# A change to a kernel

A Trainium2 kernel in raw Bass. Each change is traced through the code before it is run; then its result is given, and at the end why.

## The inputs

From the reference program:

~~~python
kernel_name = 'mk_early_fusion_d2_tok_img512_r4_1bf166'
~~~

The reference program's inputs, by name, type and shape:

~~~text
x: float32 [32, 3, 96, 96]
txt: float32 [32, 77, 128]
L0_tok_W_main: float32 [64, 768]
L0_tok_b_main: float32 [64]
L0_tok_W_sx: float32 [16, 768]
L0_tok_b_sx: float32 [16]
L0_tok_W_sy: float32 [16, 768]
L0_tok_b_sy: float32 [16]
L0_tok_ln_g: float32 [128]
L0_tok_ln_b: float32 [128]
L0_attn_qkv1_w: float32 [128, 384]
L0_attn_qkv2_w: float32 [128, 384]
L0_attn_proj_w: float32 [128, 128]
L0_attn_conv1_w: float32 [16, 6]
L0_attn_conv1_b: float32 [16]
L0_attn_conv2_w: float32 [4, 16]
L0_attn_conv2_b: float32 [4]
L0_attn_chain_logit: float32 []
L0_ffn_Wg: float32 [128, 8]
L0_ffn_W1: float32 [8, 128, 256]
L0_ffn_b1: float32 [8, 256]
L0_ffn_W2: float32 [8, 256, 128]
L0_ffn_b2: float32 [8, 128]
L1_attn_Wq: float32 [128, 128]
L1_attn_bq: float32 [128]
L1_attn_Wk: float32 [128, 128]
L1_attn_bk: float32 [128]
L1_attn_Wv: float32 [128, 128]
L1_attn_bv: float32 [128]
L1_attn_Wo: float32 [128, 128]
L1_attn_bo: float32 [128]
L1_attn_rel_k: float32 [137, 16]
L1_attn_rel_v: float32 [137, 16]
L1_ffn_router_w: float32 [128, 8]
L1_ffn_router_b: float32 [8]
L1_ffn_Wi: float32 [8, 128, 512]
L1_ffn_Wh: float32 [8, 128, 512]
L1_ffn_b: float32 [8, 512]
L1_ffn_Wo: float32 [8, 128, 128]
L1_ffn_bo: float32 [8, 128]
~~~

## The kernel

This version passes the check below. Parts that the changes do not touch are left out, as marked.

~~~python
from contextlib import ExitStack, contextmanager
import numpy as np
import concourse.bass as bass
from concourse import mybir
F32 = mybir.dt.float32
F16 = mybir.dt.float16
ALU = mybir.AluOpType
ACT = mybir.ActivationFunctionType
AX_X = mybir.AxisListType.X
B = 32
NT = 36
TX = 77
N = NT + TX
D = 128
H = 8
DK = D // H
# ... lines 17 to 20 left out
    def __init__(self, engine, sem, loop=0, per=0):
        self.engine, self.sem, self.base, self.per, self.n = engine, sem, loop * per, per, 0
# ... lines 23 to 141 left out
def norm_and_turn(nc, name, h, hT, ps, ident, eps, hn=None):
    with Phase(nc, name) as ph:
# ... lines 144 to 148 left out
        with ph.block() as block:
# ... lines 150 to 164 left out
            def _(act):
                act.wait_ge(var_ready, 1)
                act.activation(t["std"][:], t["var"][:], ACT.Sqrt, bias=eps[0:N]).then_inc(std_ready, 1)
                for k in range(B // 4):
                    act.wait_ge(turned, k + 1)
                    act.activation(hT[:, 4 * k:4 * k + 4, :], ps[:, k, 0:4 * N].rearrange("p (b n) -> p b n", n=N),
                                   ACT.Copy).then_inc(moved, 1)
# ... lines 172 to 175 left out
def after(engine, sem, count):
    if count > 0:
        engine.wait_ge(sem, count)
def logic_attention(nc, h, hT, ps, ident, dram):
# ... lines 180 to 184 left out
    PV, FIRST = N + DK, 6
    CA, CB, GA, X, Y = 0, 2, 4, 6, 7
    SCORED = (1, 3, 4, 6)
    maps = nc.dram_tensor("la_maps", (SAVED, N, C, W), F32, kind="Internal").ap()
    with Phase(nc, "la") as ph:
# ... lines 190 to 195 left out
        b1, b2, w_chain = sb("b1", [128, 1]), sb("b2", [128, 1]), sb("w_chain", [N, 1])
# ... lines 197 to 200 left out
        P, PT = sb("P", [N, 2, 2, H, PV]), sb("PT", [N, 2, W])
        S, ST = sb("S", [N, 4, 2, W]), sb("ST", [N, 2, W])
# ... lines 203 to 208 left out
        T, ych, yT = sb("T", [N, D]), sb("ych", [128, 4, N]), sb("yT", [128, N])
        top, total, inv = sb("top", [N, 2, H]), sb("total", [N, 2 * H]), sb("inv", [N, 2 * H])
        mix_top, mix_total, mix_inv = sb("mix_top", [N, H]), sb("mix_total", [N, H]), sb("mix_inv", [N, H])
        names = ("consts_in zeroed act_setup dve_setup qk_made qk_ready S_made half_made S_out ST_out top_ready shifted "
                 "conv_made hid_ready gate_made opened_ready PT_made PT1_out PT2_out V_made V_ready prod_made tail_made ln_ready tail_logged "
                 "T_ready chain_made ych_step ych_ready ET_made ET_ready base_made y_step yT_ready out_made added "
# ... lines 215 to 226 left out
        def ok(b):
            return 0 <= b < B
# ... lines 229 to 232 left out
        def banks(bank, parts=N):
# ... lines 234 to 238 left out
        def scored():
            return ps[0:N, X:X + 2, 0:HALF].rearrange("p k (s m) -> p k s m", s=4)
# ... lines 241 to 244 left out
        with ph.block() as block:
            @block.sync
            def _(sp):
                for tile, name in loads:
                    sp.dma_start(tile[:], dram[name]).then_inc(s["consts_in"], 16)
                sp.dma_start(w_chain[:], dram["la_chain"].partition_broadcast(N)).then_inc(s["consts_in"], 16)
# ... lines 251 to 269 left out
                        for hf in range(2):
                            x = slice(hf * HALF, (hf + 1) * HALF)
                            if g < G:
                                sp.dma_start(gate[g:G * R:G, :, x], opened[hf:128:2, pair % 2, i, :])\
                                  .then_inc(gates_in[pair % 2], 16)
                            else:
                                sp.dma_start(gate[G * R:N, :, x], opened[hf:8:2, pair % 2, i, :])\
                                  .then_inc(gates_in[pair % 2], 16)
                for p in range(-3, B):
                    n, f, z = p + 1, p + 2, p + 3
                    if ok(n):
                        sp.wait_ge(S_saved[n % 2], 64 * (n // 2 + 1))
                        sp.wait_ge(ln_saved[n % 2], 64 * (n // 2 + 1))
                        maps_in(n, 0)
                        last_row_in(n)
                        for g in range(1, 4):
                            maps_in(n, g)
                    if ok(p):
                        gates_out(p, 0)
                    if ok(n):
                        maps_in(n, 4)
                        maps_in(n, 5)
                    if ok(p):
                        gates_out(p, 1)
                    if ok(z):
                        sp.wait_ge(s["ST_out"], 2 * z + 2)
                        save(z, 2, ST[:], S_saved)
                    if ok(n):
                        maps_in(n, 6)
                    if ok(p):
                        gates_out(p, 2)
                    if ok(z):
                        sp.wait_ge(s["S_out"], 2 * z + 2)
                        save(z, 0, S[:, z % 4], S_saved)
                    if ok(p):
                        gates_out(p, 3)
                    if ok(f):
                        sp.wait_ge(s["ln_ready"], 2 * f + 1)
                        save(f, 4, Cr[:, f % 3:f % 3 + 1], ln_saved)
                        sp.wait_ge(s["ln_ready"], 2 * f + 2)
                        sp.wait_ge(s["tail_logged"], f + 1)
                        save(f, 5, Cl[:].unsqueeze(1), ln_saved)
            @block.gpsimd
            def _(pool):
                pool.memset(pairs[:], 0.0).then_inc(s["zeroed"], 1)
                pool.memset(left[:], 0.0).then_inc(s["zeroed"], 1)
                for p in PERIODS:
                    m, c, f, z = p - 1, p, p + 2, p + 3
                    if ok(f):
                        pool.wait_ge(s["inv_ready"], f + 1)
                        for i in range(2):
                            x = P[:, f % 2, i, :, 0:N]
                            pool.tensor_tensor(x, x, per_head(inv[:, i * H:(i + 1) * H]), ALU.mult).then_inc(s["P_ready"], 1)
                    if ok(c):
                        after(pool, s["soft_ready"], c)
                        pool.tensor_tensor(diff[:], S[:, c % 4, 1], S[:, c % 4, 0], ALU.subtract).then_inc(s["diff_ready"], 1)
                    if ok(m):
                        pool.wait_ge(s["mix_step"], 5 * m + 3)
                        pool.tensor_tensor(soft[:], soft[:], Cr[:, m % 3], ALU.add).then_inc(s["two_terms"], 1)
                    if ok(z):
                        for i in range(2):
                            pool.wait_ge(s["top_ready"], 2 * z + i + 1)
                            if i == 0:
                                after(pool, s["tail_made"], z - 1)
                            pool.tensor_tensor(P[:, z % 2, i, :, 0:N], by_head(S[:, z % 4, i]), per_head(top[:, i]),
                                               ALU.subtract).then_inc(s["shifted"], 1)
                    if ok(m):
                        pool.wait_ge(s["E_inv"], m + 1)
                        x = by_head(mix[:, m % 2])
                        pool.tensor_tensor(x, x, per_head(mix_inv[:]), ALU.mult).then_inc(s["E_ready"], 1)
            @block.tensor
            def _(pe):
                def conv(c, g):
                    slot = (G * c + g) % RING
                    if g == G:
                        pe.wait_ge(left_in[c % 2], 16 * (c // 2 + 1))
                    else:
                        pe.wait_ge(ring[slot], 16 * ((G * c + g) // RING + 1))
                    for i in range(4 if g < G else 1):
                        u = 2 * g + i // 2
# ... lines 350 to 356 stand in the diff
                        for hf in range(2):
                            x = slice(hf * HALF, (hf + 1) * HALF)
                            mm = pe.matmul(ps[64 * hf:64 * hf + 64, CA + i, 0:HALF], w1[rows].rearrange("p r o -> p (r o)"),
                                           left[:, c % 2, x] if g == G else pairs[rows, slot, x], start=True, stop=True)
                        if i % 2 or g == G:
                            mm.then_inc(s["conv_made"], 1)
                def gates(c, g):
                    if g % 2 == 0:
                        after(pe, s["opened_ready"], PAIRS * c + g // 2)
                    if g == 0:
                        after(pe, s["ET_ready"], c - 2)
                        after(pe, s["qk_ready"], min(c + 4, B))
                    pe.wait_ge(s["hid_ready"], UNITS * c + (2 * g + 2 if g < G else UNITS))
                    for i in range(4 if g < G else 1):
                        mm = pe.matmul(ps[32 * i:32 * i + 32, GA + g % 2, 0:HALF], w2[:].rearrange("p r c k -> p (r c k)"),
                                       hid[:, (2 * g + i // 2) % 4, i % 2, :], start=True, stop=True)
                    mm.then_inc(s["gate_made"], 1)
                def score(z, i, part):
                    if part == 0:
                        if i == 0:
                            pe.wait_ge(s["qk_ready"], z + 1)
                            after(pe, s["ych_ready"], z - 1)
                            after(pe, s["added"], z - 5)
                        elif i < 3:
                            pe.wait_ge(s["ST_out"], 2 * z + i)
                        else:
                            pe.wait_ge(s["S_out"], 2 * z + 1)
                    else:
                        pe.wait_ge(s["half_made"], 4 * z + i + 1)
                    for t in range(2):
                        for bank in range(2):
                            j = 2 * part + bank
                            rows = slice(32 * j, 32 * j + 32)
                            sides = k[rows, col(t)], q[rows, i % 2, col(t)]
                            mm = pe.matmul(ps[0:N, X + bank, col(2 * t + part)], *(sides if i < 2 else sides[::-1]),
                                           start=True, stop=True)
                    mm.then_inc(s["S_made"] if part else s["half_made"], 1)
# ... lines 394 to 400 stand in the diff
                def values(f):
                    pe.wait_ge(s["S_out"], 2 * min(f + 2, B))
                    pe.matmul(ps[0:N, X, 0:2 * D], hT[:, f, :], w_v[:], start=True, stop=True).then_inc(s["V_made"], 1)
                def right_product(f):
                    pe.wait_ge(s["PT1_out"], f + 1)
                    for hd in range(H):
                        mm = pe.matmul(ps[0:N, CB + hd // HB, col(hd % HB)], PT[:, 0, col(hd)], P[:, f % 2, 1, hd, 0:N],
                                       start=True, stop=True)
                    mm.then_inc(s["prod_made"], 1)
                def left_product(f):
                    pe.wait_ge(s["PT2_out"], f + 1)
                    pe.wait_ge(s["V_ready"], f + 1)
                    for hd in range(H):
                        bank, at = (CA + hd // 3, hd % 3) if hd < FIRST else (X, hd - FIRST)
                        mm = pe.matmul(ps[0:N, bank, at * PV:(at + 1) * PV], PT[:, 1, col(hd)], P[:, f % 2, 0, hd, :],
                                       start=True, stop=True)
                        if hd == FIRST - 1:
                            mm.then_inc(s["prod_made"], 1)
                    mm.then_inc(s["tail_made"], 1)
                def turn_mix(e):
                    pe.wait_ge(s["E_ready"], e + 1)
                    after(pe, s["opened_ready"], PAIRS * min(e + 3, B))
                    after(pe, s["qk_ready"], min(e + 6, B))
                    for hd in range(H):
                        tr = pe.transpose(ps[0:N, GA + hd // HB, col(hd % HB)], mix[:, e % 2, col(hd)], ident[0:N, 0:N])
                    tr.then_inc(s["ET_made"], 1)
                def attend(bank, values_of, weights):
                    for t in range(2):
                        for j in range(4):
                            mm = pe.matmul(ps[32 * j:32 * j + 32, bank, col(t)], values_of[:, 32 * j:32 * j + 32],
# ... lines 431 to 437 stand in the diff
                    after(pe, s["added"], e)
                    after(pe, s["S_out"], 2 * min(e + 6, B))
                    attend(Y, V1[:, e % 5], ET[:]).then_inc(s["base_made"], 1)
                def project(b):
                    after(pe, s["ET_ready"], b - 5)
                    after(pe, s["opened_ready"], PAIRS * min(b - 3, B))
                    for side, w in enumerate((w_n, w_m)):
                        for t in range(2):
                            mm = pe.matmul(ps[:, GA, col(2 * side + t)], w[:, t, :], hT[:, b, :], start=True, stop=True)
                    mm.then_inc(s["qk_made"], 1)
                def output(e):
                    pe.wait_ge(s["yT_ready"], e + 1)
                    pe.matmul(ps[0:N, Y, 256:256 + D], yT[:], w_out[:], start=True, stop=True).then_inc(s["out_made"], 1)
                pe.wait_ge(s["consts_in"], ALL_IN)
                pe.wait_ge(s["dve_setup"], 6)
                for p in PERIODS:
                    e, f = p - 2, p + 2
                    for g in range(STEPS):
                        if ok(p):
                            conv(p, g)
                        if g == 0 and ok(p + 1):
                            chain(p + 1)
                        if ok(p) and g:
                            gates(p, g - 1)
# ... lines 462 to 472 stand in the diff
                    if ok(e):
                        turn_mix(e)
                    if ok(f):
                        left_product(f)
                    if ok(e):
                        base(e)
                    if ok(p + 4):
                        project(p + 4)
                    if ok(e):
                        output(e)
            @block.scalar
            def _(act):
                def units(c, u):
                    act.wait_ge(s["conv_made"], UNITS * c + u + 1)
                    if u >= 4:
                        act.wait_ge(s["gate_made"], STEPS * c + (u - 4) // 2 + 1)
                    else:
                        after(act, s["gate_made"], STEPS * c - (1 if u < 2 else 0))
                    bank, n = (CA, CB)[u % 2], 2 if u < 2 * G else 1
                    act.activation(hid[:, u % 4, 0:n], ps[:, bank:bank + n, 0:HALF], ACT.Gelu_apprx_tanh, bias=b1[:])\
                       .then_inc(s["hid_ready"], 1)
                def open_gates(c, pair):
                    act.wait_ge(s["gate_made"], STEPS * c + 2 * pair + 2)
                    after(act, gates_in[pair % 2], 64 * ((PAIRS * c + pair) // 2))
                    act.activation(opened[:, pair % 2], ps[:, GA:GA + 2, 0:HALF], ACT.Tanh, bias=b2[:], scale=0.5)\
                       .then_inc(s["opened_ready"], 1)
                def turned_scores(z, i):
                    act.wait_ge(s["S_made"], 4 * z + i + 1)
                    if i == 0 and z >= 1:
                        act.wait_ge(S_saved[(z - 1) % 2], 64 * ((z - 1) // 2 + 1))
                    act.activation(as_scored(ST[:, i]), scored(), ACT.Copy).then_inc(s["ST_out"], 1)
                def turned_softmax(f):
                    act.wait_ge(s["PT_made"], 2 * f + 1)
                    after(act, s["chain_made"], f)
                    act.activation(two(PT[:, 0]), banks(CB), ACT.Copy).then_inc(s["PT1_out"], 1)
                def raise_mix(m):
                    act.wait_ge(s["mixed"], m + 1)
                    act.activation(mix[:, m % 2], mix[:, m % 2], ACT.Exp, scale=0.5).then_inc(s["E_raised"], 1)
                def raise_scores(z):
                    act.wait_ge(s["shifted"], 2 * z + 2)
                    x = P[:, z % 2].rearrange("p i h n -> p (i h) n")[:, :, 0:N]
                    act.activation(x, x, ACT.Exp).then_inc(s["P_raised"], 1)
                def raise_difference(c):
                    act.wait_ge(s["abs_ready"], c + 1)
                    act.activation(soft[:], soft[:], ACT.Exp, scale=-1.0).then_inc(s["abs_raised"], 1)
                def softplus(c):
                    act.wait_ge(s["abs_raised"], c + 1)
                    act.activation(soft[:], soft[:], ACT.Ln, bias=one[0:N]).then_inc(s["soft_logged"], 1)
                def log_right(f):
# ... lines 522 to 542 stand in the diff
                for p in PERIODS:
                    m, f, z = p - 1, p + 2, p + 3
                    for u in range(UNITS):
                        if ok(p):
                            units(p, u)
                            if u in (5, 9, 13):
                                open_gates(p, (u - 5) // 4)
                        if ok(z) and u in (3, 7):
                            turned_scores(z, u // 7)
                    if ok(p):
                        open_gates(p, 3)
                    if ok(f):
                        turned_softmax(f)
                    act.preload_act_table_set("natural_log_exp_and_others")
                    if ok(m):
                        raise_mix(m)
                    if ok(z):
                        raise_scores(z)
                    if ok(p):
# ... lines 562 to 571 stand in the diff
                def sums(f):
                    dve.wait_ge(s["P_raised"], f + 1)
                    signal(dve, dve.tensor_reduce(total[:], P[:, f % 2].rearrange("p i h n -> p (i h) n")[:, :, 0:N], AX_X, ALU.add),
                           s["sum_step"], f + 1)
                    after(dve, s["P_ready"], 2 * f)
                    dve.reciprocal(inv[:], total[:]).then_inc(s["inv_ready"], 1)
                def chained(b):
                    dve.wait_ge(s["chain_made"], b + 1)
                    y = ych[:, b % 4]
                    signal(dve, dve.tensor_scalar(y, ps[:, X, col(0)], half_mask[:, 0:1], None, ALU.mult), s["ych_step"], b + 1)
                    dve.scalar_tensor_tensor(y, ps[:, X, col(1)], half_mask[:, 1:2], y, ALU.mult, ALU.add).then_inc(s["ych_ready"], 1)
                def softplus(m):
                    dve.wait_ge(s["soft_logged"], m + 1)
                    dve.wait_ge(s["diff_ready"], m + 1)
                    dve.scalar_tensor_tensor(soft[:], diff[:], 0.0, soft[:], ALU.max, ALU.add).then_inc(s["soft_ready"], 1)
                def straight_scores(z, i):
                    dve.wait_ge(s["S_made"], 4 * z + i + 3)
                    x = S[:, z % 4, i]
                    if i == 0:
                        after(dve, s["mix_step"], 5 * (z - 3))
                    signal(dve, dve.tensor_copy(as_scored(x), scored()), s["S_out"], 2 * z + i + 1)
                    if i == 0:
                        after(dve, s["shifted"], 2 * z)
                    dve.tensor_reduce(top[:, i], by_head(x), AX_X, ALU.max).then_inc(s["top_ready"], 1)
                def mixing(m, i):
                    A = mix[:, m % 2]
                    S1, S2, chain = S[:, m % 4, 0], S[:, m % 4, 1], Cr[:, m % 3]
                    if i == 1:
                        for j in range(2):
                            dve.wait_ge(gates_in[j], 128 * (m + 1))
                        after(dve, s["ET_made"], m - 1)
                        done = dve.scalar_tensor_tensor(A, gate[:, 2], -0.5, gate[:, 0], ALU.mult, ALU.add)
                    elif i == 2:
                        dve.wait_ge(s["soft_ready"], m + 1)
                        done = dve.scalar_tensor_tensor(soft[:], gate[:, 1], 1.0, soft[:], ALU.add, ALU.mult)
                    elif i == 3:
                        done = dve.scalar_tensor_tensor(chain, gate[:, 3], 1.0, chain, ALU.add, ALU.mult)
                    elif i == 4:
                        dve.wait_ge(s["mix_step"], 5 * m + 3)
                        done = dve.scalar_tensor_tensor(A, A, 0.5, S2, ALU.add, ALU.mult)
                    elif i == 5:
                        dve.wait_ge(s["mix_step"], 5 * m + 4)
                        done = dve.scalar_tensor_tensor(A, S1, 2.0, A, ALU.mult, ALU.add)
                    done.then_inc(s["mix_step"], 1)
                    if i == 3:
                        dve.wait_ge(s["mix_step"], 5 * m + 3)
                        dve.sem_inc(s["gates_used"], 1)
                def mix_sum(m):
                    A = mix[:, m % 2]
                    dve.wait_ge(s["two_terms"], m + 1)
                    dve.wait_ge(s["mix_step"], 5 * m + 5)
                    signal(dve, dve.tensor_tensor(A, A, soft[:], ALU.add), s["mix_top_step"], 2 * m + 1)
                    dve.tensor_reduce(mix_top[:], by_head(A), AX_X, ALU.max).then_inc(s["mix_top_step"], 1)
                def mix_shift(m):
                    A = by_head(mix[:, m % 2])
                    dve.wait_ge(s["mix_top_step"], 2 * m + 2)
                    dve.tensor_tensor(A, A, per_head(mix_top[:]), ALU.subtract).then_inc(s["mixed"], 1)
                def absolute(c):
                    dve.wait_ge(s["diff_ready"], c + 1)
                    dve.scalar_tensor_tensor(soft[:], diff[:], -1.0, diff[:], ALU.mult, ALU.max).then_inc(s["abs_ready"], 1)
                def turned_softmax(f):
                    dve.wait_ge(s["PT_made"], 2 * f + 2)
                    after(dve, s["chain_made"], f)
                    dve.tensor_copy(two(PT[:, 1]), banks(CA)).then_inc(s["PT2_out"], 1)
                def values(f):
                    dve.wait_ge(s["V_made"], f + 1)
                    dve.tensor_copy(V1[:, f % 5], ps[0:N, X, 0:D])
                    after(dve, s["tail_made"], f - 1)
                    dve.tensor_copy(P[:, f % 2, 0, :, N:PV], ps[0:N, X, D:2 * D].rearrange("p (h d) -> p h d", d=DK)).then_inc(s["V_ready"], 1)
                def mix_total_of(m):
                    dve.wait_ge(s["E_raised"], m + 1)
                    signal(dve, dve.tensor_reduce(mix_total[:], by_head(mix[:, m % 2]), AX_X, ALU.add), s["E_step"], m + 1)
                    after(dve, s["E_ready"], m)
                    dve.reciprocal(mix_inv[:], mix_total[:]).then_inc(s["E_inv"], 1)
                def turned_mix(e):
# ... lines 647 to 652 stand in the diff
                    dve.wait_ge(s["ych_ready"], e + 1)
                    signal(dve, dve.scalar_tensor_tensor(yT[:], ps[:, Y, col(0)], half_mask[:, 0:1], ych[:, e % 4], ALU.mult, ALU.add),
                           s["y_step"], e + 1)
                    dve.scalar_tensor_tensor(yT[:], ps[:, Y, col(1)], half_mask[:, 1:2], yT[:], ALU.mult, ALU.add).then_inc(s["yT_ready"], 1)
                def projected(b):
                    dve.wait_ge(s["qk_made"], b + 1)
                    after(dve, s["S_made"], 4 * b)
                    for i in range(2):
                        dve.tensor_scalar(q[:, i], ps[:, GA, 0:2 * N], which[:, i:i + 1], None, ALU.mult)
                    dve.tensor_copy(k[:], ps[:, GA, 2 * N:4 * N]).then_inc(s["qk_ready"], 1)
                def add_output(e):
                    dve.wait_ge(s["out_made"], e + 1)
                    dve.tensor_tensor(h[:, e, :], ps[0:N, Y, 256:256 + D], h[:, e, :], ALU.add).then_inc(s["added"], 1)
                def setup(i, instruction):
                    signal(dve, instruction, s["dve_setup"], i)
                setup(1, dve.memset(one[:], 1.0))
                setup(2, dve.memset(tiny[:], 1e-6))
                dve.wait_ge(s["consts_in"], ALL_IN)
                setup(3, dve.tensor_tensor(w1[:], key_hot[:].unsqueeze(2).broadcast_to([128, 4, 16]),
                                           w1_rows[:].unsqueeze(1).broadcast_to([128, 4, 16]), ALU.mult))
                setup(4, dve.tensor_tensor(w2[:], g_hot[:].rearrange("p (r k) -> p r k", k=2).unsqueeze(2).broadcast_to([128, 4, 4, 2]),
                                           w2_rows[:].unsqueeze(1).unsqueeze(3).broadcast_to([128, 4, 4, 2]), ALU.mult))
                setup(5, dve.tensor_scalar(b2[:], b2[:], 0.5, None, ALU.mult))
                dve.wait_ge(s["act_setup"], 1)
                setup(6, dve.tensor_scalar(w_chain[:], w_chain[:], 0.5, 0.5, ALU.mult, ALU.add))
                for p in PERIODS:
                    m, c, e, f, z = p - 1, p, p - 2, p + 2, p + 3
                    if ok(f):
                        sums(f)
                    if ok(p + 1):
                        chained(p + 1)
                    if ok(m):
                        softplus(m)
                        for i in range(1, 6):
                            mixing(m, i)
                    if ok(z):
                        straight_scores(z, 0)
                    if ok(m):
                        mix_sum(m)
                        mix_shift(m)
                    if ok(z):
                        straight_scores(z, 1)
                    if ok(c):
                        absolute(c)
                    if ok(f):
                        turned_softmax(f)
                        values(f)
                    if ok(m):
# ... lines 701 to 706 stand in the diff
                        projected(p + 4)
                    if ok(e):
                        add_output(e)
def expert_choice(nc, h, hT, ps, ident, eps, dram):
    E, F, TOP, PLACES = 8, 256, 2 * N // 8, 32
    HALF, Q = B // 2, 4
    GROUPS = HALF // Q
    with Phase(nc, "ec") as ph:
        sb = ph.sb
        hn = sb("hn", [N, B, D])
        w_gate = sb("w_gate", [D, E])
        w1, b1 = sb("w1", [D, E, F]), sb("b1", [128, E, 2])
        w2, b2 = sb("w2", [128, E, 2, D]), sb("b2", [128, E, D])
        place_no = sb("place_no", [N, PLACES])
        consts_in = ph.sem("consts_in")
        with ph.block() as block:
            @block.sync
            def _(sp):
                sp.dma_start(w_gate[:], dram["ec_w_gate"]).then_inc(consts_in, 16)
                sp.dma_start(place_no[:], dram["ec_place_no"].partition_broadcast(N)).then_inc(consts_in, 16)
                sp.dma_start(b1[:], dram["ec_b1"]).then_inc(consts_in, 16)
                sp.dma_start(w1[:], dram["ec_w1"]).then_inc(consts_in, 16)
                sp.dma_start(w2[:], dram["ec_w2"]).then_inc(consts_in, 16)
                sp.dma_start(b2[:].rearrange("p e d -> p (e d)"), dram["ec_b2"].partition_broadcast(128)).then_inc(consts_in, 16)
        norm_and_turn(nc, "ec_norm", h, hT, ps, ident, eps, hn)
        gate, place = sb("gate", [N, B, E]), sb("place", [N, B, E])
        peak, total, inv = sb("peak", [N, B]), sb("total", [N, B]), sb("inv", [N, B])
        rows = sb("rows", [128, 2, N])
        left, best = sb("left", [128, 2, N]), sb("best", [128, 2, 4, 8])
        above, equal, rank = sb("above", [128, 2, N]), sb("equal", [128, 2, N]), sb("rank", [128, 2, N])
        room, ones = sb("room", [128, 2]), sb("ones", [128, N])
        hot, weighted = sb("hot", [N, 2, E, Q, PLACES]), sb("weighted", [N, 2, E, Q, PLACES])
        chosen_x = sb("chosen_x", [D, 2, E, HALF, PLACES])
        back = sb("back", [128, 2 * GROUPS, E, N])
        hid = sb("hid", [128, 2, 2, HALF, PLACES])
        result = sb("result", [128, 2 * GROUPS, E, D])
        names = ("scores_made shifted raised gate_ready rows_made chosen turned_back place_ready hot_ready weighted_ready "
                 "gathered chosen_x_ready turned back_ready hid_zero hid_made hid_ready out_made out_ready put_back added dve_step").split()
        s = {n: ph.sem(n) for n in names}
        wide = [N, B, E]
        def images(q):
            return slice(Q * q, Q * q + Q)
        with ph.block() as block:
            @block.tensor
            def _(pe):
                def gather(q):
                    pe.wait_ge(s["hot_ready"], q + 1)
                    after(pe, s["chosen_x_ready"], q)
                    for i in range(Q):
                        mm = pe.matmul(ps[:, i // 2, i % 2 * 256:(i % 2 + 1) * 256], hn[:, Q * q + i, :], hot[:, q % 2, :, i, :],
                                       start=True, stop=True)
                    mm.then_inc(s["gathered"], 1)
                def turn(q):
                    pe.wait_ge(s["weighted_ready"], q + 1)
                    after(pe, s["back_ready"], q)
                    for e in range(E):
                        tr = pe.transpose(ps[:, 2 + e // HB, e % HB * N:(e % HB + 1) * N],
                                          weighted[:, q % 2, e].rearrange("p i s -> p (i s)"), ident[0:N, 0:N])
                    tr.then_inc(s["turned"], 1)
                def first(n):
                    k, e = n // E, n % E
                    if e == 0:
                        pe.wait_ge(s["chosen_x_ready"], GROUPS * (k + 1))
                    for c in range(2):
                        after(pe, s["hid_ready"], 2 * n - 1 + c)
                        pe.matmul(ps[:, 4 + c, 0:HALF * TOP], w1[:, e, c * 128:(c + 1) * 128], chosen_x[:, k, e, :, 0:TOP],
                                  start=True, stop=True).then_inc(s["hid_made"], 1)
                def second(n):
                    pe.wait_ge(s["hid_ready"], 2 * n + 2)
                    after(pe, s["out_ready"], n - 1)
                    for g in range(GROUPS):
                        for c in range(2):
                            mm = pe.matmul(ps[:, 6 + n % 2, g * D:(g + 1) * D], hid[:, n % 2, c, images(g)].rearrange("p i s -> p (i s)"),
                                           w2[:, n % E, c, :], start=(c == 0), stop=(c == 1))
                    mm.then_inc(s["out_made"], 1)
                def put_back(q):
                    k = q // GROUPS
                    bank = 4 if q in (5, 7) else 0
                    pe.wait_ge(s["out_ready"], E * (k + 1))
                    pe.wait_ge(s["back_ready"], 2 * GROUPS)
# ... lines 787 to 823 left out
            def _(act):
                def take_chosen(q):
                    act.wait_ge(s["gathered"], q + 1)
                    act.activation(chosen_x[:, q // GROUPS, :, images(q % GROUPS), :].rearrange("p e i s -> p i e s"),
                                   ps[:, 0:2, :].rearrange("p k (i e s) -> p (k i) e s", e=E, s=PLACES), ACT.Copy)\
# ... lines 829 to 920 left out
def relative_attention(nc, h, hT, ps, ident, dram):
# ... lines 922 to 929 left out
    with Phase(nc, "ra") as ph:
# ... lines 931 to 943 left out
        Y2_AT, SEL_AT = (N + 1) * DK, (N + 1) * DK + 16 * H * B
# ... lines 945 to 963 left out
        with ph.block() as block:
# ... lines 965 to 983 left out
            def _(pe):
# ... lines 985 to 1025 left out
                def far_values(v):
                    if v >= 4:
                        pe.wait_ge(s["y2_dve"] if v % 2 else s["y2_act"], (v - 4) // 2 + 1)
                    for g in range(2 * v, min(2 * v + 2, G4)):
                        for r in range(4):
                            at = 4 * g + r
                            if at < N:
                                mm = pe.matmul(ps[32 * r:32 * r + 32, v % 4, g % 2 * 256:(g % 2 + 1) * 256], rel_v[:, at * DK:at * DK + 32],
                                               weights[:].rearrange("k h b n -> k (h b) n")[:, :, at], start=True, stop=True)
                    mm.then_inc(s["y2_made"], 1)
                def place(c):
# ... lines 1037 to 1042 left out
                    for hd in range(H):
                        for r in range(4):
                            n = len(range(4 * lo + r, min(4 * hi, N), 4))
                            mm = pe.matmul(ps[:, 4 + r, 0:n * B], pick[32 * r:32 * r + DK, hd, :],
                                           y2[32 * r:32 * r + DK, 0:n, hd * B:(hd + 1) * B], start=(hd == 0), stop=(hd == H - 1))
# ... lines 1048 to 1110 left out
            def _(act):
                act.wait_ge(s["consts_in"], ALL_IN)
                act.wait_ge(s["bias_set"], 1)
                for c in range(B // Q4):
                    act.wait_ge(s["q_made"], c + 1)
                    for t in range(2):
                        a = act.activation(q[:, t, Q4 * c:Q4 * c + Q4, :].rearrange("p b n -> p (b n)"), ps[:, 3 * (c % 2), 0:Q4 * N],
                                           ACT.Identity, bias=q_bias[:, t:t + 1], scale=q_scale[:, t:t + 1])
                    a.then_inc(s["q_ready"], 1)
                for u in range(CHUNKS):
                    act.wait_ge(s["far_made"], u + 1)
                    act.activation(*far_out(u, 0), ACT.Copy).then_inc(s["far_act"], 1)
                for b in range(B + 2):
# ... lines 1124 to 1126 left out
                    if b >= 2:
                        act.wait_ge(s["turned"], b - 1)
                        bank = 4 + 2 * (b % 2)
                        act.activation(weights[:, :, b - 2, :].rearrange("k (c h) n -> k c h n", c=2),
                                       ps[0:N, bank:bank + 2, 0:HB * N].rearrange("p c (h n) -> p c h n", h=HB),
                                       ACT.Copy).then_inc(s["weights_ready"], 1)
                for v in range(0, 15, 2):
                    if v == 8:
                        act.wait_ge(s["pick_made"], 1)
                        for r in range(2):
                            a = act.activation(*placed(0, r), ACT.Copy)
                        a.then_inc(s["pick_act"], 1)
                    act.wait_ge(s["y2_made"], v + 1)
                    act.activation(*far_values_out(v), ACT.Copy).then_inc(s["y2_act"], 1)
                act.wait_ge(s["pick_made"], 2)
                for r in range(2):
                    a = act.activation(*placed(1, r), ACT.Copy)
# ... lines 1144 to 1211 left out
def lstm_experts(nc, h, hT, ps, ident, eps, dram, out):
    E, K, T = 8, 2, B
# ... lines 1214 to 1217 left out
    m_dram = nc.dram_tensor("ls_masks", (T * E * K, NP), F16, kind="Internal").ap()
    w_dram = nc.dram_tensor("ls_weights", (T * E * K, N), F32, kind="Internal").ap()
    halves = (slice(0, N - 1), slice(N - 1, N))
    with Phase(nc, "ls") as ph:
# ... lines 1222 to 1231 left out
        logit, pick = sb("logit", [N, T, E]), sb("pick", [N, T, E])
        best, late = sb("best", [N, K, T]), sb("late", [N, T])
        ratio, weight = sb("ratio", [N, T]), sb("weight", [N, K, T])
        mask, wmask = sb("mask", [N, T, E, K]), sb("wmask", [N, T, E, K])
# ... lines 1236 to 1241 left out
        hT_parts = sb("hT_parts", [D, T, 2, NP], F16)
# ... lines 1243 to 1255 left out
        wide = [N, T, E]
        with ph.block() as block:
            @block.sync
            def _(sp):
# ... lines 1260 to 1293 left out
                for t in range(2, T):
                    if t + 1 < T:
# ... lines 1296 to 1298 left out
                result(T - 2)
                result(T - 1)
                sp.wait_ge(s["rows_out"], 32 * T)
            @block.tensor
            def _(pe):
# ... lines 1304 to 1311 left out
                for b in range(T):
# ... lines 1313 to 1322 left out
                for t in range(T):
# ... lines 1324 to 1348 left out
                outputs(T - 1)
            @block.scalar
            def _(act):
                def turn(i, dst):
                    act.wait_ge(s["turned_made"], i + 1)
                    act.activation(dst, ps[:, i, 0:4 * N].rearrange("p (k n) -> p k n", k=4), ACT.Copy).then_inc(s["turned_ready"], 1)
# ... lines 1355 to 1364 left out
                def high_part(q):
                    act.wait_ge(s["state_ready"], q + 1)
                    act.activation(state_parts[:, 0, q % P * 2:q % P * 2 + 2].rearrange("p e c -> p (e c)"), state[:],
                                   ACT.Copy).then_inc(s["high_ready"], 1)
                by_part = hT_parts[:].rearrange("p t i n -> p i t n")
                act.activation(by_part[:, 0, :, 0:N], hT[:], ACT.Copy).then_inc(s["hT_high"], 1)
                act.wait_ge(w_in_loaded, 16)
                act.activation(w_in_parts[:, 0], w_in[:], ACT.Copy).then_inc(s["w_in_high"], 1)
                act.wait_ge(w_rec_loaded, 16)
                act.activation(w_rec_parts[:, 0], w_rec[:], ACT.Copy).then_inc(s["w_rec_high"], 1)
# ... lines 1375 to 1380 left out
                for q in range(P * T):
# ... lines 1382 to 1395 left out
                cell_tanh(P * T - 1)
                high_part(P * T - 1)
            @block.vector
            def _(dve):
# ... lines 1400 to 1454 left out
                steps.done(dve.tensor_tensor(logit[:], ps[0:N, 6, 0:T * E].rearrange("p (t e) -> p t e", e=E),
# ... lines 1456 to 1486 left out
                for q in range(P * T):
                    if q:
                        new_state(q - 1)
                    if q // P + 1 < T:
# ... lines 1491 to 1498 left out
                q = P * T - 1
# ... lines 1500 to 1503 left out
                add_outputs(T - 1)
# ... lines 1505 to 1512 left out
        ps = ctx.enter_context(nc.psum_tensor("ps", [128, 8, BANK], F32))
# ... lines 1514 to 1531 left out
def host_layout(a):
# ... lines 1533 to 1561 left out
    stack = lambda *w: np.stack([m.reshape(D, 2, 4, DK) for m in w], axis=3).reshape(D, 2, 128)
# ... lines 1563 to 1566 left out
    which = row % 32 // DK
    P["la_which"] = np.stack([which == i for i in range(2)], 1) * np.float32(DK ** -0.5)
    r4, c8 = row % 32 // 8, row % 8
    P["la_key_hot"] = (r4[:, None] == np.arange(4)).astype(np.float32)
    P["la_w1_rows"] = np.where(c8[:, None] < 6, a["L0_attn_conv1_w"].T[c8 % 6], 0).astype(np.float32)
    P["la_g_hot"] = (row[:, None] // 16 == np.arange(8).reshape(2, 4).T.reshape(-1)).astype(np.float32)
    P["la_w2_rows"] = a["L0_attn_conv2_w"].T[row % 16]
# ... lines 1574 to 1588 left out
    P["ra_rel_k"] = np.tile(a["L1_attn_rel_k"][place].T, (H, 1))
    k = np.arange(N)
    P["ra_rel_v"] = np.zeros((N, N + 1, DK), np.float32)
    P["ra_rel_v"][:, :N] = a["L1_attn_rel_v"][np.clip(k[:, None] - k[None, :], -far, far) + far]
    P["ra_rel_v"] = P["ra_rel_v"].reshape(N, (N + 1) * DK)
    odd = np.arange(D) // DK % 2
# ... lines 1595 to 1597 left out
    for hd in range(H):
        pick[:, np.arange(DK), hd, hd * DK + np.arange(DK)] = 1.0
# ... lines 1600 to 1619 left out
~~~

## The check

Each version is built for the chip and then run in the instruction-level simulator with its race detector on. The run must end, and the outputs must be finite and agree with the reference within bounds. A version can fail by a data race, a semaphore race, a deadlock, NaN or inf, wrong values, a read of memory that it has not written, or a refusal by the build. The simulator fills memory that was never written with NaN and refuses most reads of bytes that still belong to an earlier tile. The race detector takes semaphore waits and drains, with what follows from them, as order. Queue order serves between TensorE's matmuls and transposes, except in the row-tile case below; on another engine it does not order a compute instruction's write after an earlier compute instruction's read, whatever the distance. It also counts as data races, when nothing orders them, two engines on one PSUM bank and 32-partition quadrant, reads included; two matmuls from different row tiles of one tiling mode into one bank and quadrant; and two Pool instructions in which different Q7 cores both read or both write the same 16 partitions, the cores being counted from each operand's start partition. A wait on an engine's compute instruction covers its earlier compute instructions. Most reads of SBUF or PSUM bytes last written under another tensor's name are refused, padding included.

## Change 1, to the kernel above

~~~diff
--- before.py
+++ after.py
@@ -350,7 +350,6 @@
                         if i == 0 and g == 0:
                             after(pe, s["hid_ready"], UNITS * c)
                             pe.wait_ge(s["ln_ready"], 2 * min(c + 2, B))
-                            pe.wait_ge(s["T_ready"], 2 * min(c + 2, B) - 1)
                         elif i % 2 == 0 and g:
                             pe.wait_ge(s["hid_ready"], UNITS * c + u - 1)
                         rows = slice(32 * i, 32 * i + 32)
@@ -394,7 +393,6 @@
                 def turn_softmax(f, i):
                     pe.wait_ge(s["P_ready"], 2 * f + i + 1)
                     after(pe, s["ln_ready"], 2 * f)
-                    after(pe, s["T_ready"], 2 * f)
                     for hd in range(H):
                         tr = pe.transpose(ps[0:N, (CB, CA)[i] + hd // HB, col(hd % HB)], P[:, f % 2, i, hd, 0:N], ident[0:N, 0:N])
                     tr.then_inc(s["PT_made"], 1)
@@ -431,7 +429,7 @@
                                            weights[:, col(2 * j + t)], start=True, stop=True)
                     return mm
                 def chain(b):
-                    pe.wait_ge(s["T_ready"], 2 * b + 2)
+                    pe.wait_ge(s["tail_logged"], b + 1)
                     attend(X, T[:], PT[:, 0]).then_inc(s["chain_made"], 1)
                 def base(e):
                     pe.wait_ge(s["ET_ready"], e + 1)
@@ -462,11 +460,10 @@
                         if ok(p + 3) and g in SCORED:
                             score(p + 3, SCORED.index(g), 0)
                             score(p + 3, SCORED.index(g), 1)
-                    if ok(f):
-                        turn_softmax(f, 0)
                     if ok(p):
                         gates(p, 7)
                     if ok(f):
+                        turn_softmax(f, 0)
                         turn_softmax(f, 1)
                         values(f)
                         right_product(f)
@@ -522,21 +519,16 @@
                     act.wait_ge(s["prod_made"], 2 * f + 1)
                     act.activation(two(Cr[:, f % 3]), banks(CB), ACT.Ln, bias=tiny[0:N]).then_inc(s["ln_ready"], 1)
                 def log_left(f):
-                    act.wait_ge(s["prod_made"], 2 * f + 2)
+                    act.wait_ge(s["T_ready"], 2 * f + 1)
                     if f >= 1:
                         act.wait_ge(ln_saved[(f - 1) % 2], 64 * ((f - 1) // 2 + 1))
                     x = ps[0:N, CA:CA + 2, 0:3 * PV].rearrange("p k (h n) -> p k h n", n=PV)
                     act.activation(Cl[:, 0:FIRST * N].rearrange("p (k h n) -> p k h n", k=2, n=N), x[:, :, :, 0:N],
                                    ACT.Ln, bias=tiny[0:N]).then_inc(s["ln_ready"], 1)
-                    after(act, s["chain_made"], f)
-                    act.activation(T[:, 0:FIRST * DK].rearrange("p (k h d) -> p k h d", k=2, d=DK), x[:, :, :, N:PV],
-                                   ACT.Copy, scale=w_chain[:]).then_inc(s["T_ready"], 1)
-                    act.wait_ge(s["tail_made"], f + 1)
+                    act.wait_ge(s["T_ready"], 2 * f + 2)
                     x = ps[0:N, X, 0:2 * PV].rearrange("p (h n) -> p h n", n=PV)
                     act.activation(Cl[:, FIRST * N:W].rearrange("p (h n) -> p h n", n=N), x[:, :, 0:N],
                                    ACT.Ln, bias=tiny[0:N]).then_inc(s["tail_logged"], 1)
-                    act.activation(T[:, FIRST * DK:D].rearrange("p (h d) -> p h d", d=DK), x[:, :, N:PV],
-                                   ACT.Copy, scale=w_chain[:]).then_inc(s["T_ready"], 1)
                 act.wait_ge(s["consts_in"], ALL_IN)
                 signal(act, act.activation(w_chain[:], w_chain[:], ACT.Tanh, scale=0.5), s["act_setup"], 1)
                 act.wait_ge(s["dve_setup"], 6)
@@ -562,10 +554,10 @@
                         raise_difference(p)
                     if ok(f):
                         log_right(f)
+                    if ok(f):
+                        log_left(f)
                     if ok(p):
                         softplus(p)
-                    if ok(f):
-                        log_left(f)
                     act.preload_act_table_set("gelu_apprx_tanh_and_others")
             @block.vector
             def _(dve):
@@ -647,6 +639,16 @@
                     dve.wait_ge(s["ET_made"], e + 1)
                     after(dve, s["base_made"], e)
                     dve.tensor_copy(two(ET[:]), banks(GA)).then_inc(s["ET_ready"], 1)
+                def transported(f):
+                    dve.wait_ge(s["prod_made"], 2 * f + 2)
+                    after(dve, s["chain_made"], f)
+                    dve.tensor_scalar(T[:, 0:FIRST * DK].rearrange("p (k h d) -> p k h d", k=2, d=DK),
+                                      ps[0:N, CA:CA + 2, 0:3 * PV].rearrange("p k (h n) -> p k h n", n=PV)[:, :, :, N:PV],
+                                      w_chain[:], None, ALU.mult).then_inc(s["T_ready"], 1)
+                    dve.wait_ge(s["tail_made"], f + 1)
+                    dve.tensor_scalar(T[:, FIRST * DK:D].rearrange("p (h d) -> p h d", d=DK),
+                                      ps[0:N, X, 0:2 * PV].rearrange("p (h n) -> p h n", n=PV)[:, :, N:PV],
+                                      w_chain[:], None, ALU.mult).then_inc(s["T_ready"], 1)
                 def attended(e):
                     dve.wait_ge(s["base_made"], e + 1)
                     after(dve, s["out_made"], e)
@@ -701,6 +703,8 @@
                         mix_total_of(m)
                     if ok(e):
                         turned_mix(e)
+                    if ok(f):
+                        transported(f)
                     if ok(e):
                         attended(e)
                     if ok(p + 4):
~~~

### Trace

1. Hunks, in order.
 - `conv`: drops the wait `T_ready >= 2*min(c+2,B)-1`, guarding banks CA (0,1).
 - `turn_softmax`: drops `after(pe, T_ready, 2f)`, guarding CB (2,3) and CA.
 - `chain`: waits `tail_logged >= b+1` in place of `T_ready >= 2b+2`, before reading T and writing X (6).
 - PE loop: `turn_softmax(f, 0)` moves behind `gates(p, 7)`.
 - ScalarE `log_left`: loses both T copies; waits T_ready 2f+1, then 2f+2, in place of prod_made and tail_made.
 - ScalarE loop: `log_left(f)` goes before `softplus(p)`.
 - VectorE: new `transported(f)` writes T from CA and X, increments T_ready twice, and is called between `turned_mix(e)` and `attended(e)`.

2. Constants. `gates(p, 7)` follows a loop whose last call is `gates(p, STEPS-2)`, so STEPS = 8, G = 7 and UNITS = 15, matching the one remaining row `gate[G*R:N]` with R = 16 and N = 113. Per period f = p+2, and chain in the next period runs b = (p+1)+1 = f.

3. Operands of `transported`. The first input is `[113,2,3,16]` out of `3*PV` = 387 columns of banks 0 and 1, at offset 113 of each 129. The output is T columns 0..95 as `[113,2,3,16]`. The second input is `[113,2,16]` from X, into columns 96..127. All 128 columns are written. There is one PSUM tensor input, an fp32 pointer scalar `w_chain[:]` on 113 partitions and an SBUF fp32 output. The Trainium skill's PSUM page lets VectorE read PSUM at element-aligned addresses and limits it to one PSUM tensor input, which holds. The value is scale times input, as `ACT.Copy, scale=w_chain[:]` gave.

4. Who writes w_chain last before it is read? `setup(6, ...)` on VectorE does, through `signal`, as the last write before the loop. Same-engine read-after-write needs a wait; `signal`'s body is left out, but `setup(5, ...)` and the step counters elsewhere pass an explicit count for such a dependency, and many instructions with waits lie between setup 6 and the first `transported(0)`: `sums(0)` waits P_raised 1, itself derived from PE work that starts only after `pe.wait_ge(s["dve_setup"], 6)`. That closes the order by semaphores.

5. Is T overwritten while PE still reads it? The reader is chain(f-1), count f. `after(dve, s["chain_made"], f)` stands in front; for f = 0 there is no reader, for f = 10 it asks 10, for f = 31 it asks 31. `chained(p+1)` has already waited for chain_made p+2 = f. The second write lies behind the same wait. The write-after-write with T of f-1 is ordered too, since chain(f-1) itself waited for those writes.

6. Is T complete when `chain(f)` reads it? chain waits tail_logged f+1. ScalarE reaches that instruction only after `act.wait_ge(s["T_ready"], 2 * f + 2)`, VectorE's second write, whose completion covers the first. The order is VectorE → ScalarE → PE, following from semaphore waits.

7. Bank CA, two readers. PE's first six left products give prod_made 2f+2; VectorE reads banks 0,1 and increments T_ready to 2f+1; ScalarE waits exactly that, then reads 0,1. VectorE has meanwhile moved to X. No overlap. While VectorE reads CA, PE writes heads 6 and 7 into bank 6 and later base into 7. ScalarE `log_right` may read banks 2,3 at that time, also disjoint.

8. Bank X, two readers. VectorE waits tail_made f+1, reads X, gives T_ready 2f+2; ScalarE then reads X. VectorE goes on to `attended(e)` on Y (7) and `projected` on GA. The next write to X after left_product(f) is chain(f): turn_mix and project use GA, base and output use Y. chain waits tail_logged f+1, so both reads are done. VectorE's next X read, `chained`, waits chain_made.

9. Removed wait in `conv`. In period c the CA content belongs to f = c+1. The remaining `ln_ready >= 2*(c+2)` = 2f+2 is log_left's first Ln, which waited T_ready 2f+1. VectorE's read of CA is therefore finished. At c = 0: ln_ready 4, f = 1, T_ready 3. At c = 31: min gives 32, ln_ready 64, T_ready 63 for f = 31. Closed at both ends.

10. Removed wait in `turn_softmax`. Its `ln_ready >= 2f` covers log_right(f-1), and log_left(f-1) behind T_ready 2f-1. X is not touched there. `values(f)` writes X in the same period, but chain(f-1) has passed tail_logged f already, and the score reads are covered by its S_out wait.

11. Moved `turn_softmax(f, 0)`. It writes CB; the last conv unit there is u = 13. `gates(p, 6)` asked hid_ready 15p+14, and `gates(p, 7)` now asks 15p+15, so even the later one holds. Does anything before gates(p,7) need PT_made? That gate needs units(p,14), which needs gate_made 8p+6; ScalarE's `turned_softmax(f)` comes behind `open_gates(p, 3)`, which needs gate_made 8p+8 anyway. No cycle.

12. Deadlock through the new ScalarE-on-VectorE wait. ScalarE stops in log_left(f) with softplus(p) behind it. VectorE before `transported(f)` in this period waits on, among others: P_raised f+1 (previous period's raise_scores), soft_logged p (previous softplus), E_raised m+1 (raise_mix(m), earlier in ScalarE's period), abs inputs from Pool, PT_made, V_made and ET_made from PE. PE's `turn_mix(e)` asks opened_ready 4(p+1), given by `open_gates(p, 3)` earlier, and qk_ready p+4 from the previous period. `left_product(f)` asks PT2_out and V_ready, issued by VectorE earlier. soft_logged p+1 is needed only in the next period. `ln_saved` of f-1 comes from the SP's previous period. No edge returns to softplus(p) or log_left(f).

13. Trip p = -2: f = 0, no conv, e invalid. T_ready becomes 1 and 2; log_left(0) waits 1, 2; chain(0) at p = -1 waits tail_logged 1. Trip p = 29: f = 31, T_ready 63 and 64, matching. Afterwards no `ok(f)`.

14. Cl. Its tail write still follows the ln_saved wait in program order; both Ln writes are disjoint. `soft` is still logged behind `abs_raised` and next touched by VectorE behind soft_logged. Both orders use Ln under the one preloaded set.

15. T_ready as a semaphore: all printed increments are now on VectorE, the printed waits on ScalarE. Completion there is in queue order, so 2f+1 means the first part. Any use of T_ready in the left-out SP lines 251 to 269 cannot be judged; the printed saves use ST_out, S_out, ln_ready and tail_logged.

16. Weighing. No fault was found. The riskiest new access is VectorE's read of banks 0,1 next to PE's following `conv` and ScalarE's Ln, closed by `act.wait_ge(s["T_ready"], 2 * f + 1)` together with the ln_ready wait in `conv`. The forecast is that the version passes.

Verdict before the run: it passes the check (chance of passing: 92 in 100).

### Result

The version passed the check. It also gave the right result on a Trainium2 chip.

## Why change 1 passed

A near version failed with a data race:

~~~text
PsumBankConflict: PSUM bank conflict (core 0): PE WRITE(ps) and the earlier Activation READ(ps) both use PSUM bank 6, partitions 0-31, and nothing orders them: the earlier instruction is Activation instruction #24 and engine PE is only synchronized with Activation instructions through #20.
Prior Instruction I-10487 : ACT Activation wait:S[la_T_ready]>=2 out=[dt.float32@la_Cl_set+678:[[904, 113], [1, 226]]] in=[dt.float32@ps_set+3072:[[4096, 113], [129, 2], [1, 113]], dt.float32@la_tiny_set:[[1, 113], [1, 1]], 1, 0] func=ActivationFunctionType.Ln  update:S[la_tail_logged]++1
[cut]
~~~

From that version to this one:

~~~diff
--- before.py
+++ after.py
@@ -430,5 +430,5 @@
                     return mm
                 def chain(b):
-                    pe.wait_ge(s["T_ready"], 2 * b + 2)
+                    pe.wait_ge(s["tail_logged"], b + 1)
                     attend(X, T[:], PT[:, 0]).then_inc(s["chain_made"], 1)
                 def base(e):
~~~

The easiest place to break is PSUM bank 6 (X). After the change the last two heads' product there has two readers on different engines: VectorE scales its value columns into T, gives `T_ready`, and only then does ScalarE's second Ln read the same bank and raise `tail_logged`. The next writer is `chain(b)`, whose `attend(X, ...)` writes bank 6.

`pe.wait_ge(s["tail_logged"], b + 1)` orders that write after the Ln. Because the Ln itself waited `T_ready` 2f+2, the one wait also covers VectorE's read of X and both halves of T.

The near version kept `pe.wait_ge(s["T_ready"], 2 * b + 2)`. That count now comes from VectorE and starts the Ln instead of following it. Its message shows this for f = 0: I-10487 waits `la_T_ready` >= 2, reads at 3072 = 6 × 512 and updates `la_tail_logged`, and nothing orders a PE write to bank 6 after it. The message leaves the PE instruction unnamed; it is likely `chain(0)`, which waited on the same value.

The rule is in the message and in the Trainium skill's PSUM page: two engines must not meet in one bank and quadrant.

The trace in hindsight. The forecast was right. Step 8 decided it, with step 6: both follow VectorE → ScalarE → PE and end at chain's `tail_logged` wait. Step 16 ranks banks 0 and 1 as the riskiest access, while the near version failed on bank 6, which step 8 had closed. Step 4 leans in part on the left-out body of `signal`, though its path through `dve_setup` 6 is printed; step 15 leaves SP lines open. The pass on the simulator settles both for the check. The chip gave the right result too.

To carry over. When one of two PSUM readers moves to another engine and its semaphore now starts the other reader, check that the bank's next writer waits on the last reader's completion, not on the moved semaphore.
